# Round-0 neighbour means kept in `root`, the residual half-add moved to the start of round 1, and the flag scratch moved into the arena

A Trainium2 kernel in raw Bass, reviewed for correctness before it was run.

## The reference

~~~python
import numpy as np
import jax
import jax.numpy as jnp
def _softmax(x, axis=-1):
    return jax.nn.softmax(x, axis=axis)
def _gelu(x):
    return jax.nn.gelu(x, approximate=True)
def _silu(x):
    return jax.nn.silu(x)
def _sigmoid(x):
    return jax.nn.sigmoid(x)
def _layernorm(x, axis=-1, eps=1e-05):
    m = jnp.mean(x, axis=axis, keepdims=True)
    v = jnp.var(x, axis=axis, keepdims=True)
    return (x - m) / jnp.sqrt(v + eps)
def _scatter_add(tgt, idx, src, axis=0):
    return tgt.at[idx].add(src)
def _segment_sum(src, seg, n):
    return jax.ops.segment_sum(src, seg, n)
kernel_name = 'mk_gnn_preln_d2_gnn_r8_b67702'
def setup_inputs(seed: int=0):
    np.random.seed(seed)
    _w = jnp.asarray
    def _rec_inputs():
        import jax
        import jax.numpy as jnp
        _gk = jax.random.key(seed)
        x = -0.0001006 + 1 * jax.random.normal(jax.random.fold_in(_gk, 1), (12500, 96), jnp.float32)
        src = jax.random.randint(jax.random.fold_in(_gk, 2), (200000,), 0, 12500, jnp.int32)
        dst = jax.random.randint(jax.random.fold_in(_gk, 3), (200000,), 0, 12500, jnp.int32)
        _o = jnp.argsort(dst, stable=True)
        src = src[_o]
        dst = dst[_o]
        edge_attr_32 = 0.000196303 + 1.00016 * jax.random.normal(jax.random.fold_in(_gk, 12), (200000, 32), jnp.float32)
        return (x, src, dst, edge_attr_32)
    x, src, dst, edge_attr_32 = _rec_inputs()
    def _L0_gnn_setup():
        import jax, jax.numpy as jnp
        import numpy as np
        N_NODES = 6250
        N_EDGES = 100000
        D_FEAT = 96
        L = 0.5
        key = jax.random.key(seed)
        k1, k2, k3 = jax.random.split(key, 3)
        h = jax.random.normal(k1, (N_NODES, D_FEAT), dtype=jnp.float32)
        src = jax.random.randint(k2, (N_EDGES,), 0, N_NODES, dtype=jnp.int64)
        dst = jax.random.randint(k3, (N_EDGES,), 0, N_NODES, dtype=jnp.int64)
        return {'h': h, 'src': src, 'dst': dst}
    _L0_gnn_all = _L0_gnn_setup()
    _L0_gnn_in = {k: v for k, v in _L0_gnn_all.items() if k in ()}
    del _L0_gnn_all
    def _L1_gnn_setup():
        import jax, jax.numpy as jnp
        import numpy as np
        N, E = (6250, 100000)
        DIN = DOUT = 96
        DE = 32
        def _egnn_conv(x, src, dst, edge_attr, W_msg, W_edge, W_root, b):
            msg = x[src] @ W_msg + edge_attr @ W_edge
            agg = jax.ops.segment_max(msg, dst, num_segments=x.shape[0])
            agg = jnp.where(jnp.isneginf(agg), 0.0, agg)
            return agg + x @ W_root + b
        key = jax.random.key(seed)
        ks = jax.random.split(key, 10)
        rn = lambda k, sh, sc: jax.random.normal(k, sh, jnp.float32) * sc
        return {'X': rn(ks[0], (N, DIN), 1.0), 'edge_index': jax.random.randint(ks[1], (2, E), 0, N, jnp.int32), 'edge_attr': rn(ks[2], (E, DE), 1.0), 'W1_msg': rn(ks[3], (DIN, DOUT), DIN ** (-0.5)), 'W1_edge': rn(ks[4], (DE, DOUT), DE ** (-0.5)), 'W1_root': rn(ks[5], (DIN, DOUT), DIN ** (-0.5)), 'b1': jnp.zeros((DOUT,), jnp.float32), 'W2_msg': rn(ks[6], (DOUT, DOUT), DOUT ** (-0.5)), 'W2_edge': rn(ks[7], (DE, DOUT), DE ** (-0.5)), 'W2_root': rn(ks[8], (DOUT, DOUT), DOUT ** (-0.5)), 'b2': jnp.zeros((DOUT,), jnp.float32)}
    _L1_gnn_all = _L1_gnn_setup()
    _L1_gnn_in = {k: v for k, v in _L1_gnn_all.items() if k in ('W1_msg', 'W1_edge', 'W1_root', 'b1', 'W2_msg', 'W2_edge', 'W2_root', 'b2')}
    del _L1_gnn_all
    return {'x': x, 'src': src, 'dst': dst, 'edge_attr_32': edge_attr_32, 'L1_gnn_W1_msg': _L1_gnn_in['W1_msg'], 'L1_gnn_W1_edge': _L1_gnn_in['W1_edge'], 'L1_gnn_W1_root': _L1_gnn_in['W1_root'], 'L1_gnn_b1': _L1_gnn_in['b1'], 'L1_gnn_W2_msg': _L1_gnn_in['W2_msg'], 'L1_gnn_W2_edge': _L1_gnn_in['W2_edge'], 'L1_gnn_W2_root': _L1_gnn_in['W2_root'], 'L1_gnn_b2': _L1_gnn_in['b2']}
def reference(x, src, dst, edge_attr_32, L1_gnn_W1_msg, L1_gnn_W1_edge, L1_gnn_W1_root, L1_gnn_b1, L1_gnn_W2_msg, L1_gnn_W2_edge, L1_gnn_W2_root, L1_gnn_b2):
    import jax
    import jax.numpy as jnp
    def _L0_gnn_ref(h, src, dst):
        import jax, jax.numpy as jnp
        import numpy as np
        N_NODES = 6250
        N_EDGES = 100000
        D_FEAT = 96
        L = 0.5
        N = h.shape[0]
        deg = jax.ops.segment_sum(jnp.ones_like(dst, dtype=h.dtype), dst, num_segments=N)
        inv_deg = (1.0 / jnp.maximum(deg, 1.0))[:, None]
        def mean_agg(x):
            msg_sum = jax.ops.segment_sum(x[src], dst, num_segments=N)
            return msg_sum * inv_deg
        neigh1 = mean_agg(h)
        neigh2 = mean_agg(neigh1)
        return L * neigh1 + (1.0 - L) * neigh2
    def _L1_gnn_ref(X, edge_index, edge_attr, W1_msg, W1_edge, W1_root, b1, W2_msg, W2_edge, W2_root, b2):
        import jax, jax.numpy as jnp
        import numpy as np
        N, E = (6250, 100000)
        DIN = DOUT = 96
        DE = 32
        def _egnn_conv(x, src, dst, edge_attr, W_msg, W_edge, W_root, b):
            msg = x[src] @ W_msg + edge_attr @ W_edge
            agg = jax.ops.segment_max(msg, dst, num_segments=x.shape[0])
            agg = jnp.where(jnp.isneginf(agg), 0.0, agg)
            return agg + x @ W_root + b
        src, dst = (edge_index[0], edge_index[1])
        c1 = jax.nn.leaky_relu(_egnn_conv(X, src, dst, edge_attr, W1_msg, W1_edge, W1_root, b1))
        c2 = jax.nn.leaky_relu(_egnn_conv(c1, src, dst, edge_attr, W2_msg, W2_edge, W2_root, b2))
        return c2
    edge_index = jnp.stack([src, dst])
    h = jnp.maximum(_layernorm(x, axis=-1), 0.0)
    x = x + _L0_gnn_ref(h, src, dst)
    h = jnp.maximum(_layernorm(x, axis=-1), 0.0)
    x = x + _L1_gnn_ref(h, edge_index, edge_attr_32, L1_gnn_W1_msg, L1_gnn_W1_edge, L1_gnn_W1_root, L1_gnn_b1, L1_gnn_W2_msg, L1_gnn_W2_edge, L1_gnn_W2_root, L1_gnn_b2)
    return x
_drawn_inputs = setup_inputs
def setup_inputs(seed=0):
    import zlib
    import numpy as np
    out = dict(_drawn_inputs(seed))
    spreads = {'L1_gnn_b1': (0.0, 0.308), 'L1_gnn_b2': (0.0, 0.31)}
    factors = {}
    for name, (base, spread) in spreads.items():
        noise = np.random.default_rng([zlib.crc32(name.encode()), seed]).standard_normal(out[name].shape)
        drawn = base * np.exp(spread * noise) if base else spread * noise
        out[name] = jnp.asarray(drawn.astype(out[name].dtype))
    for name, factor in factors.items():
        out[name] = (out[name] * factor).astype(out[name].dtype)
    return out
~~~

## The kernel before

This version passed the check below.

Parts that the change does not touch are left out, as marked.

~~~python
from contextlib import ExitStack
import numpy as np
import concourse.bass as bass
from concourse import mybir
F32 = mybir.dt.float32
BF16 = mybir.dt.bfloat16
I32 = mybir.dt.int32
U32 = mybir.dt.uint32
ALU = mybir.AluOpType
ACT = mybir.ActivationFunctionType
AXIS = mybir.AxisListType
P = 128
N, D = 12500, 96
E, DE = 200000, 32
GRP = 4
GROUPS = -(-E // (P * GRP))
COLS = GROUPS * GRP
SLOTS = P * COLS
RING = 8
UNIT = 4
HOTS = 4
SCANS = 4
PLAN = {r: {0: (9, 2), 1: (9, 3)} for r in (0, 1)} | {r: {0: (9, 0)} for r in (2, 3)}
SWEEPS = -(-GROUPS // RING)
LAST = GROUPS - (SWEEPS - 1) * RING
W = GRP * P
WHOLE = E // P
REST = E - P * WHOLE
SIDES = {r: {e: (SWEEPS - 1) // span for e, (span, _) in PLAN[r].items()} for r in PLAN}
ASIDE = {r: {(b + 1) * PLAN[r][e][0] * RING + PLAN[r][e][1]: (e, b) for e in PLAN[r] for b in range(SIDES[r][e])} for r in PLAN}
TILES = -(-N // P)
LEFT = N - (TILES - 1) * P
CHUNK = 7
CHUNKS = TILES // CHUNK
NPAD = P * TILES
X = D + 2
WIDE = NPAD + P
BIG = float(np.finfo(np.float32).max)
EPS = 1e-5
SLOPE = 0.01
ROUNDS = 4
ARENA = 10112
BANK = 512
PREP_START = 3
PREP_ALL = 17
PREP_MAX = 21
# ... lines 47 to 64 left out
def has(k, lag):
    return 0 <= k - lag < CHUNKS if known(k) else True
def gnn(nc, x, srcs, cur, prev, nxt, cur_r, prev_r, eat, wm1, we1, wr1, b1, wm2, we2, wr2, b2, out):
    with ExitStack() as ctx:
        def sb(name, shape, dt=F32):
            return ctx.enter_context(nc.sbuf_tensor(name, shape, dt))
        def sem(name):
            return ctx.enter_context(nc.semaphore(name))
        def sems(name, of, slots=0):
            one = (lambda n: [sem(f"{n}_slot{s}") for s in range(slots)]) if slots else sem
            return {k: one(f"{name}_{k}") for k in of}
        flags = nc.dram_tensor("flags", (SLOTS,), F32).ap()
        tables = [nc.dram_tensor(f"table{r}", (NPAD, D), F32).ap() for r in range(ROUNDS)]
        comp = sb("comp", [X, WIDE])
        xs = sb("xs", [P, TILES * D])
        root = sb("root", [P, TILES * D])
        part = [root[:, k * COLS:(k + 1) * COLS] for k in range(6)]
        cur_i, prev_i, next_i = (part[k].bitcast(I32) for k in range(3))
        hi_i, relf = prev_i, part[1]
        node1, startf, endf = part[3:6]
        row_cur, row_prev, row_flag = part[0].bitcast(I32), part[1].bitcast(I32), part[2]
        src_sb = sb("src_sb", [P, COLS], U32)
        meta = sb("meta", [P, 3, COLS], BF16)
        base = sb("base", [1, COLS], I32)
        node_base = sb("node_base", [1, TILES], I32)
        base_f = sb("base_f", [1, TILES])
        counts = sb("counts", [1, TILES])
        rows = sb("rows", [P, RING, GRP, X])
        side = sb("side", [P, 2, GRP, X])
        tail = sb("tail", [P, COLS - WHOLE, X])
        arena = sb("arena", [P, ARENA])
        def carve(at, shape, dt=F32, parts=P):
            n = int(np.prod(shape[1:]))
            w = n if dt == F32 else n // 2
            v = arena[0:parts, at:at + w]
            v = v if dt == F32 else v.bitcast(dt)
            names = "abcd"[:len(shape) - 1]
            if len(names) > 1:
                v = v.rearrange(f"p ({' '.join(names)}) -> p {' '.join(names)}",
                                **{c: m for c, m in zip(names, shape[1:])})
            return v, at + w
        hot, at = carve(0, [P, HOTS, GRP, P])
        tile_hot, at2 = carve(at, [P, HOTS, GRP, TILES], BF16)
        fe, at = carve(at, [P, 2, UNIT * W])
        run, at = carve(at, [D, SCANS, W], parts=D)
        runT, at = carve(at, [P, SCANS, GRP, D])
        assert max(at, at2) <= ARENA
        start_b, _ = carve(0, [P, COLS], BF16)
        win_c, at = carve(0, [P, 2, CHUNK, X])
        spread_c, at = carve(at, [P, 2, CHUNK, P])
        hbuf, at = carve(at, [P, 2, CHUNK, D])
        nout, at = carve(at, [P, 2, CHUNK, D])
        hT, at = carve(at, [D + 1, 2, CHUNK * P], parts=D + 1)
        tmp, at = carve(at, [P, CHUNK, D])
        win_f, at = carve(at, [X, 2, CHUNK, P], parts=X)
        assert at <= ARENA
        scale = sb("scale", [P, TILES])
        rel_c = sb("rel_c", [P, 2, CHUNK])
        node_rel = sb("node_rel", [P, TILES])
        tile_at = sb("tile_at", [P, TILES])
        stats = sb("stats", [P, 2, CHUNK, 6])
        mv = sb("mv", [P, 2, CHUNK, 2])
        std = sb("std", [P, 2, CHUNK])
        rstd = sb("rstd", [P, 2, CHUNK])
# ... lines 129 to 139 left out
        ps = ctx.enter_context(nc.psum_tensor("ps", [P, 8 * BANK], F32))
        WIN, ROWS, RUNT, COUNT = 0, 2 * BANK, 6 * BANK, 2 * BANK
        IDS = 4 * BANK
        ids = ps[:, IDS:IDS + P]
        TRANS, PROD = 2 * BANK, 4 * BANK
        SPREAD = {0: (4 * BANK, 6 * BANK), 1: (0, 0), 2: (0, 0), 3: (4 * BANK, 6 * BANK)}
        LAG_SPREAD = {0: 1, 1: 0, 2: 0, 3: 1}
        LAG_PROD = {1: 2, 2: 2}
        LAGS = {0: 1, 1: 3, 2: 3, 3: 1}
        POOL_HOTS = {0: 3, 1: 7, 2: 5, 3: 4}
        rounds, sums, maxima, projected = range(ROUNDS), (0, 1), (2, 3), (1, 2)
        s_dst, s_next, s_src, s_w = sem("dst_in"), sem("next_dst_in"), sem("src_in"), sem("weights_in")
        s_row, flag_row, s_flags = sem("dst_rows_in"), sem("flag_row_steps"), sem("flags_stored")
        s_x = sems("x_in", range(CHUNKS // 2))
        const, xpad = sem("constants_made"), sem("x_padding_made")
        pool_go, dve_go = sem("pool_goes_on"), sem("dve_goes_on")
        prep, dveinit, cleared = sem("prep_steps"), sem("dve_init"), sem("comp_cleared")
        ranked = sem("ranks_in_psum")
        tail_in = sem("tail_rows_landed")
        side_in = {(r, e): [sem(f"side_rows_landed_{r}_{e}_half{k}") for k in range(2)] for r in rounds for e in PLAN[r]}
        landed = [sem(f"rows_landed_slot{k}") for k in range(RING)]
        fe_in = sems("flags_and_edge_features_in", maxima, 2)
        ids_ready, ids_placed = sem("node_ids_in_rows"), sem("column_numbers_in_psum")
        hot_ready, picked = sems("onehots_ready", rounds), sems("window_ready", rounds)
        folded = sems("window_in_comp", rounds)
        tile_ready, counted = sem("tile_onehots_ready"), sem("segments_counted")
        count_steps = sem("count_steps")
        rows_ps, scanned = sems("rows_in_psum", maxima), sems("scanned", maxima)
        runT_ps, runT_sb = sems("running_transposed", maxima), sems("running_in_sbuf", maxima)
        wins = sems("windows_copied", rounds)
        win_ps, win_sb = sems("windows_transposed", rounds), sems("windows_in_sbuf", rounds)
        spread_1h, spread_ps = sems("spread_onehots_of_pool", rounds), sems("nodes_in_psum", rounds)
        spread_1h_dve = sems("spread_onehots_of_dve", [r for r in rounds if POOL_HOTS[r] < CHUNK])
        rel_ready, stepA = sems("node_rel_ready", rounds), sems("node_steps", rounds)
        stats_done, aggr_done, std_done = (sems(n, (0, 1)) for n in ("stats_done", "aggr_done", "std_done"))
        rstd_done, nbias_done, normed = (sems(n, (0, 1)) for n in ("rstd_done", "nbias_done", "normed"))
        ht_ps, ht_sb = sems("transposed", projected), sems("transposes_copied", projected)
        prod, root_sb = sems("products_ready", projected), sems("root_ready", projected)
        out_sb = sems("table_rows_ready", projected)
        tstored = sems("table_stored", rounds, 2)
        out_stored = sem("output_stored")
        STEPS = {0: 4, 1: 2, 2: 2, 3: 3}
        READ = {0: 3, 1: 1, 2: 1, 3: 1}
        def table_view(t, q):
            return t[bass.ds(q * (CHUNK * P), CHUNK * P), :].rearrange("(t p) d -> p t d", p=P)
        def chunk(buffer, q):
            return buffer[:, bass.ds(q * (CHUNK * D), CHUNK * D)].rearrange("p (t d) -> p t d", t=CHUNK)
        def came(r, slot):
            return 16 * sum(min(WHOLE - g * GRP, GRP) for k in range(r) for g in range(slot, GROUPS, RING) if g not in ASIDE[k])
        def sweeps(engine, r, body):
            marked = sorted({g // RING for g in ASIDE[r]})
            def passed(i):
                return {seat: sum(g // RING < i and g % RING == seat for g in ASIDE[r]) for _, seat in PLAN[r].values()}
            body(0, RING, passed(0), {})
            next_to = 1
            for at in marked + [SWEEPS - 1]:
                if next_to < at:
                    with engine.Fori(next_to, at) as i:
                        body(i, RING, passed(at), {})
                if at >= next_to:
                    body(at, RING if at < SWEEPS - 1 else LAST, passed(at), {g % RING: ASIDE[r][g] for g in ASIDE[r] if g // RING == at})
                next_to = at + 1
        def side_rows(engine, r, e, b, p):
            span, seat = PLAN[r][e]
            at = bass.ds(b * (span * RING * GRP) + (span * RING + seat) * GRP, GRP)
            for k, row in enumerate(numbers(engine.engine, src_sb[p:p + 1, at], N - 1)):
                engine.dma_start(side[p:p + 1, e, k, 0:D], tables[r][bass.ds(row, 1), :]).then_inc(side_in[r, e][k % 2], 16)
        def tail_rows(engine, r):
            for p in range(REST):
                row, = numbers(engine.engine, src_sb[p:p + 1, WHOLE:WHOLE + 1], N - 1)
                engine.dma_start(tail[p:p + 1, 0, 0:D], tables[r][bass.ds(row, 1), :]).then_inc(tail_in, 16)
        def side_sums(engine, r, e):
            for s in range(2):
                engine.wait_ge(tstored[r][s], 16 * (CHUNKS // 2))
            if e == 0:
                engine.wait_ge(prep, PREP_ALL)
# ... lines 216 to 227 left out
        def _(sp):
            sp.wait_ge(xpad, 1)
            def load_x(g):
                t0, t1 = 2 * CHUNK * g, min(2 * CHUNK * (g + 1), TILES - 1)
                sp.dma_start(xs[:, t0 * D:t1 * D].rearrange("p (t d) -> p t d", d=D),
                             x[t0 * P:t1 * P, :].rearrange("(t p) d -> p t d", p=P)).then_inc(s_x[g], 16)
                if t1 == TILES - 1:
                    sp.dma_start(xs[0:LEFT, t1 * D:], x[t1 * P:N, :]).then_inc(s_x[g], 16)
            for g in range(3):
                load_x(g)
            for q in range(CHUNKS):
                sp.wait_ge(normed[0], q + 1)
                sp.dma_start(table_view(tables[0], q), hbuf[:, q % 2]).then_inc(tstored[0][q % 2], 16)
                if q % 2 == 0 and 3 + q // 2 < CHUNKS // 2:
                    load_x(3 + q // 2)
                elif q == 1:
                    sp.dma_start(src_sb[:, :], srcs.bitcast(U32)).then_inc(s_src, 16)
            sp.dma_start(cur_i, cur).then_inc(s_dst, 16)
            sp.dma_start(prev_i, prev).then_inc(s_dst, 16)
            sp.dma_start(next_i, nxt).then_inc(s_next, 16)
            def store_table(r):
                with sp.Fori(0, CHUNKS // 2) as i:
                    for s in range(2):
                        if r == 0:
                            sp.wait_ge(stepA[0], (i * 2 + s) * STEPS[0] + READ[0])
                        else:
                            sp.wait_ge(out_sb[r], i * 2 + (s + 1))
                        sp.dma_start(table_view(tables[r + 1], i * 2 + s), nout[:, s]).then_inc(tstored[r + 1][s], 16)
            def load_units(r):
                def unit(i, u, n):
                    if after(i, 1):
                        sp.wait_ge(scanned[r], i * RING + (u * UNIT - UNIT))
                    at = bass.ds(i * (RING * W) + u * UNIT * W, n * W)
                    sp.dma_start(fe[0:D, u, 0:n * W],
                                 flags[at].rearrange("(a n) -> a n", a=1).to_broadcast([D, n * W])).then_inc(fe_in[r][u], 16)
                    sp.dma_start(fe[D:P, u, 0:n * W], eat[:, at]).then_inc(fe_in[r][u], 16)
                for s in range(2):
                    sp.wait_ge(tstored[r][s], 16 * (CHUNKS // 2))
                sp.wait_ge(root_sb[r - 1], CHUNKS)
                for u in range(2):
                    unit(0, u, UNIT)
                tail_rows(sp, r)
                span, seat = PLAN[r][0]
                units = 2 * span
                with sp.Fori(0, SIDES[r][0]) as b:
                    sp.wait_ge(rows_ps[r], b * (span * RING) + (seat + 1))
                    for t in range(units):
                        unit(b * span + (1 + t // 2), t % 2, UNIT)
                        for p in range(t * P // units, (t + 1) * P // units):
                            side_rows(sp, r, 0, b, p)
                with sp.Fori(SIDES[r][0] * span + 1, SWEEPS - 1) as i:
                    for u in range(2):
                        unit(i, u, UNIT)
                unit(SWEEPS - 1, 0, UNIT)
                unit(SWEEPS - 1, 1, LAST - UNIT)
            side_sums(sp, 0, 0)
            store_table(0)
            sp.dma_start(row_cur, cur_r).then_inc(s_row, 16)
            sp.dma_start(row_prev, prev_r).then_inc(s_row, 16)
            sp.wait_ge(flag_row, 3)
            sp.dma_start(flags.rearrange("(p k) -> p k", p=P), row_flag).then_inc(s_flags, 16)
            side_sums(sp, 1, 0)
            store_table(1)
            sp.wait_ge(s_flags, 16)
            load_units(2)
            store_table(2)
            load_units(3)
            with sp.Fori(0, CHUNKS - 1) as q:
                sp.wait_ge(stepA[3], q * STEPS[3] + STEPS[3])
                sp.dma_start(table_view(out, q), chunk(xs, q)).then_inc(out_stored, 16)
            sp.wait_ge(stepA[3], CHUNKS * STEPS[3])
            t0 = TILES - CHUNK
            sp.dma_start(out[t0 * P:(TILES - 1) * P, :].rearrange("(t p) d -> p t d", p=P),
                         xs[:, t0 * D:(TILES - 1) * D].rearrange("p (t d) -> p t d", d=D)).then_inc(out_stored, 16)
            sp.dma_start(out[(TILES - 1) * P:N, :], xs[0:LEFT, (TILES - 1) * D:]).then_inc(out_stored, 16)
            sp.wait_ge(out_stored, 16 * (CHUNKS + 1))
        @block.gpsimd
        def _(pool):
# ... lines 306 to 323 left out
            for r in range(ROUNDS):
                for s in range(2):
                    pool.wait_ge(tstored[r][s], 16 * (CHUNKS // 2))
                used = picked[r] if r in sums else rows_ps[r]
                for g in range(GROUPS):
                    if g in ASIDE[r]:
                        continue
                    if g >= RING:
                        pool.wait_ge(used, (g - RING if g - RING not in ASIDE[r] else g - 2 * RING) + 1)
                    for j in range(GRP):
                        c = g * GRP + j
                        if c >= WHOLE:
                            continue
                        pool.indirect_dma_start(rows[:, g % RING, j, 0:D], None, tables[r][:, :],
                                                bass.IndirectOffsetOnAxis(src_sb[:, c:c + 1], 0)
                                                ).then_inc(landed[g % RING], 16)
                pool.wait_ge(folded[r], COLS)
                def spread(k, s):
                    if not has(k, 0):
                        return
                    pool.wait_ge(rel_ready[r], k + 1)
                    if after(k, 2):
                        pool.wait_ge(spread_ps[r], k - 1)
                    pool.sem_inc(pool_go, 1)
                    for j in range(POOL_HOTS[r]):
# ... lines 349 to 352 left out
        def _(act):
# ... lines 354 to 364 left out
            def norm(k, q, s):
                act.wait_ge(nbias_done[k], q + 1)
                if after(q, 2):
                    if k == 0:
                        act.wait_ge(tstored[0][s], (q // 2) * 16)
                    else:
                        act.wait_ge(ht_ps[1], q - 1)
# ... lines 372 to 380 left out
            for r in range(ROUNDS):
# ... lines 382 to 387 left out
                def windows(g, slot):
                    act.wait_ge(picked[r], g + 1)
                    for j, at in enumerate(numbers(act.engine, base[0:1, bass.ds(g * GRP, GRP)])):
                        if not (known(g) and g == 0 and j == 0):
                            act.wait_ge(folded[r], g * GRP + j)
                        act.copy(comp[0:D, bass.ds(at, P)], ps[0:D, WIN + slot % 2 * BANK + j * P:WIN + slot % 2 * BANK + (j + 1) * P]
                                 ).then_inc(folded[r], 1)
                def extract(i, n, seen, here):
                    for j in range(n):
                        g = i * RING + j
# ... lines 398 to 401 left out
                if r:
                    act.wait_ge(win_sb[r - 1], CHUNKS)
                    act.wait_ge(stepA[r - 1], CHUNKS * STEPS[r - 1])
                    if r - 1 in projected:
                        act.wait_ge(root_sb[r - 1], CHUNKS)
                else:
                    act.wait_ge(const, 12)
                    act.wait_ge(prep, PREP_ALL)
                act.copy(ids, iota_b[:, :]).then_inc(ids_placed, 1)
                if r in sums:
                    act.wait_ge(s_src, 16)
                    side_sums(act, r, 1)
                else:
                    sweeps(act, r, extract)
                    copy_running(GROUPS - 1, LAST - 1)
                    windows(GROUPS - 2, LAST - 2)
                    windows(GROUPS - 1, LAST - 1)
                if r == 0:
                    act.wait_ge(count_steps, 4)
                ahead = 1 if r == 1 else 2
                def starts_of(k):
                    return numbers(act.engine, node_base[0:1, bass.ds(k * CHUNK, CHUNK)])
                def windows_of(k, s, starts):
                    w = X if r == 0 else D
                    if after(k, 2):
                        act.wait_ge(win_ps[r], k - 1)
                    for j, at in enumerate(starts):
                        act.copy(win_f[0:w, s, j, :], comp[0:w, bass.ds(at, P)]).then_inc(wins[r], 1)
                def stage_rel(k, s):
                    if after(k, 2):
                        act.wait_ge(spread_1h[r], (k - 1) * POOL_HOTS[r])
                        if r in spread_1h_dve:
                            act.wait_ge(spread_1h_dve[r], (k - 1) * (CHUNK - POOL_HOTS[r]))
                    act.copy(rel_c[:, s], node_rel[:, bass.ds(k * CHUNK, CHUNK)]).then_inc(rel_ready[r], 1)
                def nodes(k, s):
                    if known(k) and k == 0:
                        if r:
                            stage_rel(0, 0)
                        first = starts_of(0)
                        act.wait_ge(folded[r], COLS)
                        windows_of(0, 0, first)
                        if ahead == 2:
                            windows_of(1, 1, starts_of(1))
                    if not known(k) or k + ahead < CHUNKS:
                        coming = starts_of(k + ahead)
                    if has(k, 0):
                        act.wait_ge(win_ps[r], k + 1)
                        if after(k, 2):
                            act.wait_ge(spread_ps[r], k - 1)
                        w = X if r == 0 else D
                        act.copy(win_c[:, s, :, 0:w], ps[:, 0:CHUNK * P].rearrange("p (t c) -> p t c", c=P)[:, :, 0:w]
                                 ).then_inc(win_sb[r], 1)
                    if r in projected and has(k, LAG_PROD[r] + 1):
                        q, qs = k - LAG_PROD[r] - 1, (s + LAG_PROD[r] + 1) % 2
                        act.wait_ge(prod[r], q + 1)
                        if after(q, 2):
                            act.wait_ge(tstored[r + 1][qs], (q - qs) * 8)
                        pv = ps[:, PROD:PROD + CHUNK * 256].rearrange("p (t c) -> p t c", c=256)
                        act.copy(nout[:, qs], pv[:, :, 0:D]).then_inc(out_sb[r], 1)
                        rv = pv[:, :, D:2 * D]
                        if known(q) and q == CHUNKS - 1:
                            act.wait_ge(prod[r], CHUNKS + 1)
                            rv = ps[:, SPREAD[r][qs]:SPREAD[r][qs] + CHUNK * P].rearrange("p (t c) -> p t c", c=P)[:, :, 0:D]
                        act.copy(chunk(root, q), rv).then_inc(root_sb[r], 1)
                    if r == 1 and has(k, 1):
                        deviation(1, k - 1, 1 - s)
# ... lines 468 to 476 left out
        def _(pe):
# ... lines 478 to 486 left out
            for r in range(ROUNDS):
                def gathered(g, i, j, seen, here):
                    if j in here:
                        e, b = here[j]
# ... lines 491 to 500 left out
                    return got
                def sum_windows(i, n, seen, here):
                    w = X if r == 0 else D
                    for j in range(n):
# ... lines 505 to 516 left out
                        if r == 0:
                            pe.wait_ge(tile_ready, g + 1)
                            last = known(g) and g == GROUPS - 1
                            pe.matmul(ps[0:1, COUNT:COUNT + GRP * TILES], ones_b[:, :],
                                      tile_hot[:, j % HOTS].rearrange("p k t -> p (k t)"),
                                      start=(known(g) and g == 0), stop=last, skip_group_check=True).then_inc(counted, 1)
                def rows_of(i, g, slot, seen, here):
                    u, q = slot // UNIT, slot % UNIT
                    if q == 0:
# ... lines 526 to 543 left out
                def pick(g, slot):
# ... lines 545 to 552 left out
                    m.then_inc(picked[r], 1)
                def max_windows(i, n, seen, here):
                    for j in range(n):
                        g = i * RING + j
# ... lines 557 to 564 left out
                else:
# ... lines 566 to 570 left out
                    pick(GROUPS - 1, LAST - 1)
                pe.wait_ge(folded[r], COLS)
                w = X if r == 0 else D
                lag = LAG_SPREAD[r]
                def nodes(k, s):
                    if has(k, 0):
                        pe.wait_ge(wins[r], k * CHUNK + CHUNK)
                        if after(k, 1):
                            pe.wait_ge(win_sb[r], k)
                            if lag == 0:
                                pe.wait_ge(stepA[r], (k - 1) * STEPS[r] + READ[r])
                        for j in range(CHUNK):
                            m = pe.transpose(ps[:, j * P:j * P + w], win_f[0:w, s, j, :], ident[0:w, 0:w])
                        m.then_inc(win_ps[r], 1)
                    if r in projected and has(k, LAG_PROD[r]):
# ... lines 586 to 588 left out
                        else:
                            pe.wait_ge(stepA[2], q * STEPS[2] + STEPS[2])
                        if after(q, 1):
                            pe.wait_ge(ht_sb[r], q)
# ... lines 593 to 595 left out
                    if has(k, lag):
# ... lines 597 to 601 left out
                        if lag and after(q, 2):
                            pe.wait_ge(stepA[r], (q - 2) * STEPS[r] + READ[r])
                        at_spread = SPREAD[r][qs]
                        for j in range(CHUNK):
                            m = pe.matmul(ps[:, at_spread + j * P:at_spread + j * P + w], spread_c[:, qs, j, :],
                                          win_c[:, qs, j, 0:w], start=True, stop=True)
                        m.then_inc(spread_ps[r], 1)
                    if r in projected and has(k, LAG_PROD[r]):
                        q, qs = k - LAG_PROD[r], (s + LAG_PROD[r]) % 2
# ... lines 611 to 621 left out
                        if last:
                            pe.wait_ge(stepA[r], q * STEPS[r] + READ[r])
                            at_spread = SPREAD[r][qs]
                            for j in range(CHUNK):
# ... lines 626 to 630 left out
        def _(dve):
# ... lines 632 to 636 left out
            dve.memset(wcat[:], 0.0).then_inc(dveinit, 1)
            dve.memset(xs[LEFT // 32 * 32:P, (TILES - 1) * D:], 0.0).then_inc(xpad, 1)
            step(dve.memset(eps[:], EPS))
            def stats_of(k, q, s):
# ... lines 641 to 651 left out
            def invert(k, q, s):
# ... lines 653 to 657 left out
                dve.scalar_tensor_tensor(nbias[:, s], mv[:, s, :, 0], -1.0, rstd[:, s], ALU.mult,
                                         ALU.mult).then_inc(nbias_done[k], 1)
            for q in range(CHUNKS + 1):
                if q < CHUNKS:
                    if q % 2 == 0:
                        dve.wait_ge(s_x[q // 2], 32 if q == CHUNKS - 2 else 16)
                    stats_of(0, q, q % 2)
                if q:
# ... lines 666 to 689 left out
            for r in range(ROUNDS):
# ... lines 691 to 702 left out
                def fold(g, slot):
                    w = X if r == 0 else D
                    dve.wait_ge(picked[r], g + 1)
                    for j, at in enumerate(numbers(dve.engine, base[0:1, bass.ds(g * GRP, GRP)])):
# ... lines 707 to 709 left out
                        of = WIN + slot % 2 * BANK + j * P
                        dve.tensor_tensor(win, win, ps[0:w, of:of + P], ALU.add).then_inc(folded[r], 1)
                def scan(i, g, slot):
                    if slot % UNIT == 0:
# ... lines 714 to 723 left out
                    dve.tensor_tensor_scan(run[:, slot % SCANS], fe[0:D, slot // UNIT, q * W:(q + 1) * W],
                                           ps[0:D, ROWS + slot % 2 * BANK:ROWS + slot % 2 * BANK + W], initial,
                                           ALU.min, ALU.max).then_inc(scanned[r], 1)
                def stage_ids(g, j, here):
                    if after(g, RING):
                        dve.wait_ge(picked[0], g - (RING - 1))
                    to = side[:, here[j][0]] if j in here else rows[:, j]
                    dve.tensor_copy(to[:, :, D + 1], node1[:, bass.ds(g * GRP, GRP)]).then_inc(ids_ready, 1)
                def add_windows(i, n, seen, here):
                    for j in range(n):
                        g = i * RING + j
# ... lines 735 to 738 left out
                        fold(g, j)
                def run_maxima(i, n, seen, here):
                    for j in range(n):
                        g = i * RING + j
                        scan(i, g, j)
                        hots(g, j)
                for s in range(2):
                    dve.wait_ge(tstored[r][s], 16 * (CHUNKS // 2))
                dve.wait_ge(ids_placed, r + 1)
                if r in sums:
# ... lines 749 to 752 left out
                if r == 0:
                    dve.wait_ge(s_next, 16)
                    step(dve.tensor_tensor(endf, cur_i, next_i, ALU.not_equal))
                    step(dve.tensor_tensor(relf, relf, endf, ALU.mult))
                    step(dve.scalar_tensor_tensor(relf, endf, -1.0, relf, ALU.add, ALU.add))
                    step(dve.tensor_copy(meta[:, 2, :], relf))
                    assert steps[0] == PREP_MAX
                    dve.wait_ge(cleared, 1)
                if r == 1:
                    dve.wait_ge(wins[0], TILES)
                    dve.memset(comp[0:D, :], 0.0).then_inc(cleared, 1)
                    dve.wait_ge(cleared, 2)
                    dve.wait_ge(s_row, 32)
                    dve.tensor_tensor(row_flag, row_cur, row_prev, ALU.not_equal).then_inc(flag_row, 1)
                    dve.wait_ge(flag_row, 1)
                    dve.tensor_scalar(row_flag, row_flag, -2.0, 1.0, ALU.mult, ALU.add).then_inc(flag_row, 1)
                    dve.wait_ge(flag_row, 2)
                    dve.tensor_scalar(row_flag, row_flag, BIG, None, ALU.mult).then_inc(flag_row, 1)
                sweeps(dve, r, add_windows if r in sums else run_maxima)
                if r == 0:
                    dve.wait_ge(counted, GROUPS)
                    count = ps[0:1, COUNT:COUNT + GRP * TILES].rearrange("p (k t) -> p t k", k=GRP)
                    dve.tensor_reduce(counts[:], count, AXIS.X, ALU.add).then_inc(count_steps, 1)
                    dve.wait_ge(count_steps, 1)
                    dve.tensor_tensor_scan(base_f[:], iota_1[0:1, 0:1].to_broadcast([1, TILES]), counts[:], 0.0,
                                           ALU.mult, ALU.add).then_inc(count_steps, 1)
                    dve.wait_ge(count_steps, 2)
                    dve.tensor_tensor(base_f[:], base_f[:], counts[:], ALU.subtract).then_inc(count_steps, 1)
                    dve.wait_ge(count_steps, 3)
                    dve.tensor_copy(node_base[:], base_f[:]).then_inc(count_steps, 1)
                dve.wait_ge(folded[r], COLS)
                lag = LAG_SPREAD[r]
                if r in projected:
                    dve.memset(hT[D:D + 1], 1.0).then_inc(dve_go, 1)
                def spread_of(k, s):
                    dve.wait_ge(rel_ready[r], k + 1)
                    if after(k, 2):
                        dve.wait_ge(spread_ps[r], k - 1)
                    for j in range(POOL_HOTS[r], CHUNK):
                        dve.tensor_scalar(spread_c[:, s, j, :], iota_1[:, :], rel_c[:, s, j:j + 1],
                                          None, ALU.is_equal).then_inc(spread_1h_dve[r], 1)
                def nodes(k, s):
                    if r == 0 and has(k, 0):
# ... lines 796 to 802 left out
                        dve.tensor_tensor(node_rel[:, at], win_c[:, s, :, D + 1], tile_at[:, at],
                                          ALU.subtract).then_inc(dve_go, 1)
                    if r in projected and has(k, LAG_PROD[r]):
                        q, qs = k - LAG_PROD[r], (s + LAG_PROD[r]) % 2
                        dve.wait_ge(ht_ps[r], q + 1)
                        if after(q, 2):
                            dve.wait_ge(prod[r], q - 1)
                        dve.tensor_copy(hT[0:D, qs, :], ps[0:D, TRANS:TRANS + CHUNK * P]).then_inc(ht_sb[r], 1)
                    if r == 1 and has(k, 1):
                        invert(1, k - 1, 1 - s)
                    if r in spread_1h_dve:
                        if lag == 0:
                            if known(k) and k == 0:
                                spread_of(0, 0)
                            if not known(k) or k + 1 < CHUNKS:
                                spread_of(k + 1, 1 - s)
                        elif has(k, 0):
                            spread_of(k, s)
                    if not has(k, lag):
                        return
                    q, qs = k - lag, (s + lag) % 2
                    n = STEPS[r]
                    def a(ins, done):
                        ins.then_inc(stepA[r], 1)
                        if done < n:
                            dve.wait_ge(stepA[r], q * n + done)
                    dve.wait_ge(spread_ps[r], q + 1)
                    sv = ps[:, SPREAD[r][qs]:SPREAD[r][qs] + CHUNK * P].rearrange("p (t c) -> p t c", c=P)
                    agg, here = sv[:, :, 0:D], chunk(xs, q)
                    at = bass.ds(q * CHUNK, CHUNK)
                    by = scale[:, at].unsqueeze(2).to_broadcast([P, CHUNK, D])
                    if after(q, 1):
                        dve.wait_ge(stepA[r], q * n)
                    if r == 0:
                        a(dve.tensor_scalar(scale[:, at], sv[:, :, D], 1.0, None, ALU.max), 1)
                        dve.sem_inc(dve_go, 1)
                        a(dve.reciprocal(scale[:, at], scale[:, at]), 2)
                        if after(q, 2):
                            dve.wait_ge(tstored[1][qs], (q - qs) * 8)
                        a(dve.tensor_tensor(nout[:, qs], agg, by, ALU.mult), 3)
                        a(dve.scalar_tensor_tensor(here, nout[:, qs], 0.5, here, ALU.mult, ALU.add), 4)
                    elif r == 1:
                        a(dve.tensor_tensor(tmp[:], agg, by, ALU.mult), 1)
                        a(dve.scalar_tensor_tensor(here, tmp[:], 0.5, here, ALU.mult, ALU.add), 2)
                        dve.wait_ge(stepA[1], q * n + n)
                        stats_of(1, q, qs)
                    else:
                        if not after(q, 1):
                            dve.wait_ge(root_sb[r - 1], CHUNKS)
                        a(dve.tensor_tensor(tmp[:], agg, chunk(root, q), ALU.add), 1)
                        if r == 2 and after(q, 2):
                            dve.wait_ge(ht_ps[2], q - 1)
                        a(dve.scalar_tensor_tensor(hbuf[:, qs], tmp[:], SLOPE, tmp[:], ALU.mult, ALU.max), 2)
                        if r == 3:
                            a(dve.tensor_tensor(here, here, hbuf[:, qs], ALU.add), 3)
                pipeline(dve, nodes, LAGS[r])
_INS = ["x", "srcs", "cur", "prev", "nxt", "cur_r", "prev_r", "eat", "W1_msg", "W1_edge", "W1_root", "b1",
        "W2_msg", "W2_edge", "W2_root", "b2"]
def kernel(x, src, dst, edge_attr_32, L1_gnn_W1_msg, L1_gnn_W1_edge, L1_gnn_W1_root, L1_gnn_b1,
# ... lines 862 to 864 left out
    def by_batch(v):
        return np.ascontiguousarray(v.reshape(COLS, P).T)
    fill = SLOTS - E
    srcs = by_batch(np.pad(np.asarray(src), (0, fill)))
# ... lines 869 to 876 left out
    for name, value in zip(_INS, values):
        a = np.ascontiguousarray(value)
        arrays[f"in_{name}"] = a
        args.append(nc.dram_tensor(f"in_{name}", a.shape, mybir.dt.from_np(a.dtype), kind="ExternalInput").ap())
    args.append(nc.dram_tensor("out_0", (N, D), F32, kind="ExternalOutput").ap())
# ... lines 882 to 885 left out
~~~

## The change

The round-0 node phase should get shorter. Each chunk's neighbour mean is written straight into its own place in `root`, so the two-slot `nout` buffer and its wait on table stores leave the DVE chain, and four node steps become three. The add of half the first mean into `xs` is done in one batch at the start of round 1. Since `root` now holds live data, the row scratch for the segment flags moves to arena columns that are idle between the round-0 and round-1 node phases, with new waits guarding both reuses.

~~~diff
--- before.py
+++ after.py
@@ -81,9 +81,8 @@
         part = [root[:, k * COLS:(k + 1) * COLS] for k in range(6)]
         cur_i, prev_i, next_i = (part[k].bitcast(I32) for k in range(3))
         hi_i, relf = prev_i, part[1]
         node1, startf, endf = part[3:6]
-        row_cur, row_prev, row_flag = part[0].bitcast(I32), part[1].bitcast(I32), part[2]
         src_sb = sb("src_sb", [P, COLS], U32)
         meta = sb("meta", [P, 3, COLS], BF16)
         base = sb("base", [1, COLS], I32)
         node_base = sb("node_base", [1, TILES], I32)
@@ -109,8 +108,13 @@
         run, at = carve(at, [D, SCANS, W], parts=D)
         runT, at = carve(at, [P, SCANS, GRP, D])
         assert max(at, at2) <= ARENA
         start_b, _ = carve(0, [P, COLS], BF16)
+        row_cur, at = carve(at2, [P, COLS])
+        row_prev, at = carve(at, [P, COLS])
+        row_flag, at = carve(at, [P, COLS])
+        assert at <= ARENA
+        row_cur, row_prev = row_cur.bitcast(I32), row_prev.bitcast(I32)
         win_c, at = carve(0, [P, 2, CHUNK, X])
         spread_c, at = carve(at, [P, 2, CHUNK, P])
         hbuf, at = carve(at, [P, 2, CHUNK, D])
         nout, at = carve(at, [P, 2, CHUNK, D])
@@ -169,17 +173,18 @@
         wins = sems("windows_copied", rounds)
         win_ps, win_sb = sems("windows_transposed", rounds), sems("windows_in_sbuf", rounds)
         spread_1h, spread_ps = sems("spread_onehots_of_pool", rounds), sems("nodes_in_psum", rounds)
         spread_1h_dve = sems("spread_onehots_of_dve", [r for r in rounds if POOL_HOTS[r] < CHUNK])
+        first_half = sem("first_half_of_neighbours_in_x")
         rel_ready, stepA = sems("node_rel_ready", rounds), sems("node_steps", rounds)
         stats_done, aggr_done, std_done = (sems(n, (0, 1)) for n in ("stats_done", "aggr_done", "std_done"))
         rstd_done, nbias_done, normed = (sems(n, (0, 1)) for n in ("rstd_done", "nbias_done", "normed"))
         ht_ps, ht_sb = sems("transposed", projected), sems("transposes_copied", projected)
         prod, root_sb = sems("products_ready", projected), sems("root_ready", projected)
         out_sb = sems("table_rows_ready", projected)
         tstored = sems("table_stored", rounds, 2)
         out_stored = sem("output_stored")
-        STEPS = {0: 4, 1: 2, 2: 2, 3: 3}
+        STEPS = {0: 3, 1: 2, 2: 2, 3: 3}
         READ = {0: 3, 1: 1, 2: 1, 3: 1}
         def table_view(t, q):
             return t[bass.ds(q * (CHUNK * P), CHUNK * P), :].rearrange("(t p) d -> p t d", p=P)
         def chunk(buffer, q):
@@ -251,9 +256,10 @@
                         if r == 0:
                             sp.wait_ge(stepA[0], (i * 2 + s) * STEPS[0] + READ[0])
                         else:
                             sp.wait_ge(out_sb[r], i * 2 + (s + 1))
-                        sp.dma_start(table_view(tables[r + 1], i * 2 + s), nout[:, s]).then_inc(tstored[r + 1][s], 16)
+                        of = chunk(root, i * 2 + s) if r == 0 else nout[:, s]
+                        sp.dma_start(table_view(tables[r + 1], i * 2 + s), of).then_inc(tstored[r + 1][s], 16)
             def load_units(r):
                 def unit(i, u, n):
                     if after(i, 1):
                         sp.wait_ge(scanned[r], i * RING + (u * UNIT - UNIT))
@@ -281,8 +287,9 @@
                 unit(SWEEPS - 1, 0, UNIT)
                 unit(SWEEPS - 1, 1, LAST - UNIT)
             side_sums(sp, 0, 0)
             store_table(0)
+            sp.wait_ge(spread_ps[0], CHUNKS)
             sp.dma_start(row_cur, cur_r).then_inc(s_row, 16)
             sp.dma_start(row_prev, prev_r).then_inc(s_row, 16)
             sp.wait_ge(flag_row, 3)
             sp.dma_start(flags.rearrange("(p k) -> p k", p=P), row_flag).then_inc(s_flags, 16)
@@ -418,8 +425,11 @@
                     windows(GROUPS - 1, LAST - 1)
                 if r == 0:
                     act.wait_ge(count_steps, 4)
                 ahead = 1 if r == 1 else 2
+                if r == 1:
+                    act.wait_ge(s_flags, 16)
+                    act.wait_ge(first_half, CHUNKS)
                 def starts_of(k):
                     return numbers(act.engine, node_base[0:1, bass.ds(k * CHUNK, CHUNK)])
                 def windows_of(k, s, starts):
                     w = X if r == 0 else D
@@ -767,8 +777,11 @@
                     dve.wait_ge(flag_row, 1)
                     dve.tensor_scalar(row_flag, row_flag, -2.0, 1.0, ALU.mult, ALU.add).then_inc(flag_row, 1)
                     dve.wait_ge(flag_row, 2)
                     dve.tensor_scalar(row_flag, row_flag, BIG, None, ALU.mult).then_inc(flag_row, 1)
+                    for q in range(CHUNKS):
+                        dve.scalar_tensor_tensor(chunk(xs, q), chunk(root, q), 0.5, chunk(xs, q), ALU.mult,
+                                                 ALU.add).then_inc(first_half, 1)
                 sweeps(dve, r, add_windows if r in sums else run_maxima)
                 if r == 0:
                     dve.wait_ge(counted, GROUPS)
                     count = ps[0:1, COUNT:COUNT + GRP * TILES].rearrange("p (k t) -> p t k", k=GRP)
@@ -836,13 +849,13 @@
                     if r == 0:
                         a(dve.tensor_scalar(scale[:, at], sv[:, :, D], 1.0, None, ALU.max), 1)
                         dve.sem_inc(dve_go, 1)
                         a(dve.reciprocal(scale[:, at], scale[:, at]), 2)
-                        if after(q, 2):
-                            dve.wait_ge(tstored[1][qs], (q - qs) * 8)
-                        a(dve.tensor_tensor(nout[:, qs], agg, by, ALU.mult), 3)
-                        a(dve.scalar_tensor_tensor(here, nout[:, qs], 0.5, here, ALU.mult, ALU.add), 4)
+                        dve.sem_inc(dve_go, 1)
+                        a(dve.tensor_tensor(chunk(root, q), agg, by, ALU.mult), 3)
                     elif r == 1:
+                        if not after(q, 1):
+                            dve.wait_ge(first_half, CHUNKS)
                         a(dve.tensor_tensor(tmp[:], agg, by, ALU.mult), 1)
                         a(dve.scalar_tensor_tensor(here, tmp[:], 0.5, here, ALU.mult, ALU.add), 2)
                         dve.wait_ge(stepA[1], q * n + n)
                         stats_of(1, q, qs)
~~~

## The check

The check is the build for the chip, then a run in the instruction-level simulator with its race detector on. The run must end, and the outputs must be finite and agree with the reference within bounds. The ways it can end:

A. it passes
B. a data race: two accesses to the same memory (SBUF, PSUM or DRAM) that nothing orders, a PSUM bank conflict among them
C. a semaphore race: a wait that different increments can meet, or an increment or clear that is not ordered with a wait and can change what the wait sees
D. deadlock or hang: instructions wait on each other for ever, whether the build finds the cycle, the simulator stops, or the run times out
E. NaN or inf turns up in an output or on the way
F. wrong values: finite, but they differ from the reference by more than the check allows
G. a read of memory that was never written or still holds another tile's data, or an access out of bounds
H. the build refuses the kernel: no space, an operand or instruction that the hardware rules do not allow, or a check of the builder such as low-precision accumulation
I. the chip stops the program with an error

## The review, before the run

**Layout.** `hot` ends at 2048 and `tile_hot` at 2832. The new scratch is `row_cur` [2832,4396), `row_prev` [4396,5960) and `row_flag` [5960,7524), below 10112. It overlaps `spread_c` [1372,3164), `hbuf` [3164,4508), `nout` [4508,5852) and `hT` [5852,7644). It misses `hot`, `win_c`, `tmp` and `win_f`. `fe` and `run` also overlap, but only rounds 2 and 3 use them.

**Loading the scratch.** The last round-0 reader of `spread_c` is the PE, covered by `sp.wait_ge(spread_ps[0], CHUNKS)`. The `hbuf` stores were awaited through `tstored[0]` in `side_sums`. `nout` and `hT` are idle in round 0. Safe.

**Root in round 0.** All six parts are prep scratch. `node1` is last read by `stage_ids` in the sweep, which ends before `dve.wait_ge(folded[r], COLS)`. Fourteen chunks of 672 columns fill all 9408, so no column is read unwritten.

**Root from round 0 to round 1.**
- DVE waits for both `tstored[1]` slots at 112 before the batch add, which covers its own writes and the DMA reads.
- ACT overwrites `root` in round 1 only after `act.wait_ge(first_half, CHUNKS)` and the `tstored[1]` waits in `side_sums`.

**Counts.**
- `STEPS[0]` is 3 and `READ[0]` is 3. SP waits for 3q+3, PE for (q-2)*3+3, and ACT for 42 at the end. DVE gives exactly 42.
- `first_half` gets 14 increments and both waits ask for 14.
- Table-1 stores may now be in flight together on one semaphore. The partial wait on `tstored[1]` is gone and the remaining waits ask for the full 112, so no wait is ambiguous.
- `dve_go` has no visible waiter, so its extra `sem_inc` shifts no count.

**xs.** Nothing reads `xs` between its old update point and the batch add. Round 1 waits for `first_half` at q = 0 before its own update. The result is still x + 0.5·neigh1 + 0.5·neigh2, with `scale` kept.

**Deadlock.** The flags store needs `flag_row` 3, which needs `s_row` 32, which needs only round-0 work. ACT's wait on `s_flags` comes after its side gathers, and nothing the flags store needs comes after that wait. No cycle.

**Scratch reuse in round 1.** `hbuf` and `nout` are written by ACT after `act.wait_ge(s_flags, 16)`. Pool writes `spread_c` after `rel_ready[1]`, which ACT gives after that wait. DVE's copies into `hT` follow `ht_ps`, downstream of the same wait.

**Least trusted place.** `dve.memset(hT[D:D+1], 1.0)` in round 1 writes partition 96, columns 5852 to 7644, covering `row_flag` there. The SP flags DMA reads `row_flag`. The memset waits only for `folded[1]`, which DVE increments itself; ACT's `s_flags` wait does not gate it.

The link that remains is indirect. SP issues its round-1 side-row DMAs after the flags DMA on the same queue. Their `side_in` should gate PE's `picked[1]`, and therefore the folds and the memset. The PE wait itself lies in omitted lines. The Trainium skill's DMA page says a later descriptor's completion on the same engine and queue implies that the earlier one finished reading. That is the needed direction, but it is weaker than a semaphore.

The old version leaned on the same thing. ACT's round-1 write of `root` chunk 4 (columns 2688 to 3360) overlapped the old `row_flag` (3128 to 4692), and the only visible `s_flags` wait was on SP after `store_table(1)`. That version passed with the detector on, so this ordering is probably accepted again. In time, the flags DMA ends a whole sweep before the memset.

**Build.** Register-offset `chunk(...)` operands were already used for DVE outputs and as an SP DMA source (`chunk(xs, q)`). The change adds one semaphore, to about 135. Dtypes are unchanged.

Chances: A 72, B 17, C 2, D 2, E 1, F 2, G 1, H 3, I 0.

Forecast: A

## The result

The version failed with a data race.

~~~text
RaceCondition: Single-core race (core 0)
WRITE(arena) without proper synchronization with prior op READ(arena) that updates flags_stored to 16, but this WRITE only waited on flags_stored >= 0. The prior op is SDMA packets on HWDGE queue of SP (qSPDynamicHW) engines 0,1,2,3,4,5,6,7,8,9,10,11,12,13,14,15 (#2666 on engine 0).
Prior Instruction I-5153 :  SP DMACopy wait:S[flag_row_steps]>=3 out=[dt.float32@flags_set:[[1564, 128], [1, 1564]]] in=[dt.float32@arena_set+5960:[[10112, 128], [1, 1564]]] queue=qSPDynamicHW mode=Copy oob_is_err=True cce_op=AluOpType.bypass single_packet=False ant_dge_precooked=True  update:S[flags_stored]+=16
Current Instruction I-81667 : DVE Memset wait:S[window_in_comp_1]>=1564 out=[dt.float32@arena_set+976604:[[10112, 1], [1, 1792]]] mode=Const constant=1065353216  update:S[dve_goes_on]++1
~~~

## The repair

A later version passed the same check. Against the failing version:

~~~diff
--- before.py
+++ after.py
@@ -789,18 +789,20 @@
                     dve.wait_ge(count_steps, 1)
                     dve.tensor_tensor_scan(base_f[:], iota_1[0:1, 0:1].to_broadcast([1, TILES]), counts[:], 0.0,
                                            ALU.mult, ALU.add).then_inc(count_steps, 1)
                     dve.wait_ge(count_steps, 2)
                     dve.tensor_tensor(base_f[:], base_f[:], counts[:], ALU.subtract).then_inc(count_steps, 1)
                     dve.wait_ge(count_steps, 3)
                     dve.tensor_copy(node_base[:], base_f[:]).then_inc(count_steps, 1)
                 dve.wait_ge(folded[r], COLS)
                 lag = LAG_SPREAD[r]
+                if r == 1:
+                    dve.wait_ge(s_flags, 16)
                 if r in projected:
                     dve.memset(hT[D:D + 1], 1.0).then_inc(dve_go, 1)
                 def spread_of(k, s):
                     dve.wait_ge(rel_ready[r], k + 1)
                     if after(k, 2):
                         dve.wait_ge(spread_ps[r], k - 1)
                     for j in range(POOL_HOTS[r], CHUNK):
                         dve.tensor_scalar(spread_c[:, s, j, :], iota_1[:, :], rel_c[:, s, j:j + 1],
                                           None, ALU.is_equal).then_inc(spread_1h_dve[r], 1)
~~~

## Why

The fault is a write after read on the arena, between `row_flag` and `hT`.

**The overlap.** `hot` takes 4·4·128 = 2048 words. `tile_hot` takes 784 more, so `at2` is 2832. `COLS` is 1564, which puts `row_flag` at 2832 + 2·1564 = 5960, ending at 7524. This agrees with `arena_set+5960` in the message. In the node layout `win_c`, `spread_c`, `hbuf` and `nout` take 1372, 1792, 1344 and 1344 words, so `hT` spans [5852, 7644). The memset's offset 976604 is 96·10112 + 5852, that is partition 96, column 5852, for 1792 words. It covers all 1564 words of `row_flag` on that partition.

**The order of events.**
1. In round 1, DVE finishes `row_flag` and raises `flag_row` to 3.
2. SP then issues `sp.dma_start(flags.rearrange("(p k) -> p k", p=P), row_flag)`, which reads the scratch and raises `s_flags` to 16 when done.
3. DVE goes on to the batch add and the sweep. It then waits `dve.wait_ge(folded[r], COLS)`, the `window_in_comp_1]>=1564` in the message.
4. DVE runs `dve.memset(hT[D:D + 1], 1.0)`.

In round 1 every increment of `folded[1]` comes from DVE's own `fold`, so that wait says nothing about the store. The change puts `act.wait_ge(s_flags, 16)` on ACT alone. ACT's wait reaches the later copies into `hT[0:D]`, because they follow `ht_ps[1]`. It does not reach the memset, which runs before the node pipeline. Hence "only waited on flags_stored >= 0".

Before the change `row_flag` lay in `root`, columns [3128, 4692), so this memset did not touch it. The move created the pair.

**Why the indirect link does not serve.** The folds should depend on side rows that SP issues after the flags store. The Trainium skill's DMA page guarantees that an earlier descriptor has finished reading only within one queue of one engine, and says a narrow later DMA tells nothing about a wide earlier DMA's other engines. The prior op in the message spans engines 0 to 15. The message does not say whether the detector refused the link for that reason or never credits it. The PE's waits on the side rows are in omitted lines.

**The repair.** One statement does it: `if r == 1:` with `dve.wait_ge(s_flags, 16)` before the memset. Only one DMA raises `s_flags`, so 16 means that the store has read its source and landed. This is a real order between the two accesses and does not merely quiet the check. It cannot deadlock: the store needs `flag_row` at 3, which DVE raised before its sweep. Round 2's memset needs nothing new, since DVE has already passed the wait. The other lines in the repair's diff are context.

The later version passed with only this statement added. So `root` holding the means, `first_half`, the three-step count, the `spread_ps[0]` wait and the unthrottled table-1 stores needed no change to pass. The evidence does not settle whether the memset would ever have overtaken the store in a timed run.

## On a chip

Harm is possible but looks unlikely: nothing shown proves the read finished on all 16 engines, yet the store may issue once `flag_row` is 3, before DVE's round-1 sweep, and the memset comes after that sweep. If the memset did win, partition 96's flags, entries 150144 to 151707 of `flags`, could be 1.0 where ±`BIG` belongs, and there the min/max scans of rounds 2 and 3 would cap carried maxima at 1.0 and fail to reset them at segment starts. This rests on the code and the DMA page's rule that the ordering a kernel author has is the completion semaphore; no chip run is shown.

## The review in hindsight

The review found the exact pair, `dve.memset(hT[D:D+1], 1.0)` against the flags store, with the right columns, and called it the least trusted place. It then forecast A.

Two steps went wrong. It took the same-queue property as ordering ("That is the needed direction") without asking how many engines each DMA covers. The property holds per engine, and a one-row gather need not cover every engine that a 128-partition store uses.

It also wrote "The old version leaned on the same thing". That overlooked a wait. In the old version ACT's first write over `row_flag` is `root` chunk 4, and just before it, for q = 4, stands `act.wait_ge(tstored[r + 1][qs], (q - qs) * 8)`, a wait for 32. That means two 128-partition table-2 stores, issued by SP after the flags store, had completed. This is a stronger link than side rows, so the earlier pass says little about the memset.

The printed code showed the gap without a run: DVE has no `s_flags` wait in any printed line, and a suspicion left open on an indirect chain should have moved the forecast to B.

## What to carry to other kernels

When scratch moves into a shared arena, list every later writer of the new columns, one-off memsets of constant rows included, and check that each write is ordered after any DMA still reading there, for instance because the writer's own engine has waited on that DMA's completion semaphore, or because the write runs downstream of such a wait. A wait on another engine covers only what runs downstream of it. A later DMA on the same queue that uses fewer engines is no substitute for that semaphore: the DMA page limits its read-finished guarantee to a single engine. Before citing an earlier pass as precedent, find the wait that ordered the earlier pair.
